# A change to a kernel

A Trainium2 kernel in raw Bass. Each change is traced through the code before it is run; then its result is given, and at the end why.

## The inputs

From the reference program:

~~~python
kernel_name = 'mk_xattn_ffn_d1_seqx_r4_dd53a2'
~~~

The reference program's inputs, by name, type and shape:

~~~text
x: float32 [16, 100, 256]
ctx_1024: float32 [16, 361, 256]
L0_xattn_q_w: float32 [256, 256]
L0_xattn_q_b: float32 [256]
L0_xattn_k_w: float32 [256, 256]
L0_xattn_k_b: float32 [256]
L0_xattn_v_w: float32 [256, 256]
L0_xattn_v_b: float32 [256]
L0_xattn_o_w: float32 [256, 256]
L0_xattn_o_b: float32 [256]
L0_ffn_router_w: float32 [8, 256]
L0_ffn_gate_w: float32 [8, 1024, 256]
L0_ffn_up_w: float32 [8, 1024, 256]
L0_ffn_down_w: float32 [8, 256, 1024]
~~~

## The kernel

This version passes the check below. Parts that the changes do not touch are left out, as marked.

~~~python
from contextlib import ExitStack
import numpy as np
import concourse.bass as bass
from concourse import mybir
F32 = mybir.dt.float32
F32R = mybir.dt.float32r
BF16 = mybir.dt.bfloat16
I32 = mybir.dt.int32
U32 = mybir.dt.uint32
ALU = mybir.AluOpType
ACT = mybir.ActivationFunctionType
AX = mybir.AxisListType
B, S, D = 16, 100, 256
H, DH, WINDOW = 16, 16, 64
E, FF, TOPK = 8, 1024, 2
EPS = 1e-5
TOK = B * S
P = 128
DC = D // P
HC = H // DC
FC = FF // P
NPAIR = B // 2
PT = 2 * S
QH = 4
NQ = 2 * H // QH
GRP = 4
ROWS = 112
TILE = GRP * ROWS
MAXT = -(-TOK // TILE)
REGION = (MAXT + 1) * TILE
RW = D + 1
MAXTILES = TOPK * TOK // TILE + E
NEG = -1e30
WT = DC * FF
WC = WT // 2
WCH = 6
WE = 3 * WT
FIELD = 6
assert MAXTILES < 1 << FIELD
C_ID, C_ROPE = 0, 128
C_MASK = C_ROPE + 4 * S
C_HEAD = C_MASK + S
C_PAR = C_HEAD + HC
C_TRI = C_PAR + 2
C_ONE = C_TRI + 128
C_EXP = C_ONE + 128
C_BASE = C_EXP + E
C_THR = C_BASE + E
C_LT = C_THR + E * MAXT
C_ALL = C_LT + (E + 1) * E
def shape_constants():
# ... lines 52 to 70 left out
    c[:, C_THR:C_LT] = np.tile(np.where(np.arange(MAXT), TILE * np.arange(MAXT), -1), E)
# ... lines 72 to 76 left out
    col = np.arange(TILE)
    slot = np.broadcast_to(col % ROWS * GRP + col // ROWS + 1, (S, TILE)).astype(np.float32)
    return c, rows, pads, np.ascontiguousarray(slot)
def build(nc, x, ctxT, wT, bT, brow, rwT, ffw, consts, rownum, padrows, slotno, out):
    ctx = ExitStack()
    with ctx:
        def sb(name, shape, dt=F32):
            return ctx.enter_context(nc.sbuf_tensor(name, shape, dt))
        def bank(name):
            return ctx.enter_context(nc.psum_tensor(name, [P, 512], F32))
        def sem(name):
            return ctx.enter_context(nc.semaphore(name))
        att_ctx = ctx.enter_context(ExitStack())
        def att_sb(name, shape, dt=F32):
            return att_ctx.enter_context(nc.sbuf_tensor(name, shape, dt))
        slots = nc.dram_tensor("slots", (E * REGION, RW), F32, kind="Internal").ap()
# ... lines 93 to 129 left out
        before = sb("before", [S, 3, E], BF16)
# ... lines 131 to 134 left out
        wacc = sb("wacc", [S, E])
        credit = sb("credit", [1, 3 + GRP])
        table = sb("table", [1, 1])
        cnt = sb("cnt", [P, E])
# ... lines 139 to 147 left out
        plan = sb("plan", [1, E], I32)
        xin = sb("xin", [ROWS, GRP, RW])
        w_raw = sb("w_raw", [P, WE])
        w_hi0 = sb("w_hi0", [P, WE], F32R)
# ... lines 152 to 179 left out
        w_lo = [w_lo0, sb("w_lo1", [P, WE], F32R)]
        idnext = sb("idnext", [ROWS, GRP], I32)
        idnow = sb("idnow", [ROWS, GRP], I32)
        x_hi = sb("x_hi", [P, DC, TILE], F32R)
        x_lo = sb("x_lo", [P, DC, TILE], F32R)
        act = sb("act", [P, 2, TILE])
        h_sb = sb("h_sb", [P, 2, TILE])
        h_hi = sb("h_hi", [P, FC, TILE], F32R)
        h_lo = sb("h_lo", [P, FC, TILE], F32R)
        y_sb = sb("y_sb", [ROWS, GRP, D])
        yT = sb("yT", [P, DC, TILE])
        b_small = bank("b_small")
        b_proj = bank("b_proj")
        b_o = bank("b_o")
# ... lines 194 to 198 left out
        b_xt = [b_proj, b_pv]
        b_y = [b_o, b_small]
        def rank_bank(i):
            return b_pt if i == NPAIR - 2 else b_small
        wq, wk, wv, wo = (attw[:, n] for n in range(4))
        def tiles_of(engine, e):
            mask = (1 << FIELD) - 1
            word = engine.value_load(plan[0:1, bass.ds(e, 1)], min_val=0, max_val=(1 << 2 * FIELD) - 1)
            lo, hi = (engine.snap((word >> n * FIELD) & mask if n else word & mask) for n in range(2))
            return lo, hi, engine.snap((hi - 1) & mask)
        def wpart(w):
            return (w[:, 0:WT].rearrange("p (c f) -> p c f", c=DC),
                    w[:, WT:2 * WT].rearrange("p (c f) -> p c f", c=DC),
                    w[:, 2 * WT:3 * WT].rearrange("p (f d) -> p f d", d=D))
# ... lines 213 to 300 left out
        s_hlo = sem("s_hlo")
        s_down = sem("s_down")
        s_y = sem("s_y")
        s_yT = sem("s_yT")
        s_yt = sem("s_yt")
# ... lines 306 to 309 left out
        def tokens(i):
            return slice(i * PT, (i + 1) * PT)
        @block.sync
        def _(sp):
            def load_rows(n, lo, hi):
                sp.dma_start(ctx_all[:, :, lo * PT:hi * PT], ctxT[:, :, lo * PT:hi * PT]).then_inc(s_ctx[n], 16)
                sp.dma_start(x_all[:, 2 * lo:2 * hi, :], x[2 * lo:2 * hi].rearrange("b s d -> s b d")
                             ).then_inc(s_x[n], 16)
# ... lines 318 to 328 left out
            def key_blocks(i):
                sp.wait_ge(s_krot, i + 1)
                if i >= 2:
                    sp.wait_ge(s_s, NQ * (i - 1))
                for c in range(0 if i else 1, DC):
                    for h in range(HC):
                        r = slice(h * DH, (h + 1) * DH)
                        sp.dma_start(kblk[r, i % 2, c, h, :],
                                     krot[r, 2 * c:2 * c + 2, :].rearrange("p b s -> p (b s)")
                                     ).then_inc(s_kblk[c], 16)
            def store_x2(i):
                sp.wait_ge(s_x2, i + 1)
                sp.dma_start(out[tokens(i), :].rearrange("(b s) d -> s b d", b=2),
                             x_all[:, 2 * i:2 * i + 2, :]).then_inc(s_out, 16)
            def second_weights(k):
                sp.wait_ge(s_wlo, k + 1)
                sp.dma_start(w_raw[:, k * WC:(k + 1) * WC],
                             ffw[1][:, k * WC:(k + 1) * WC]).then_inc(s_raw[k], 16)
# ... lines 347 to 364 left out
            sp.dma_start(xin[:, :, :].rearrange("p g w -> p (g w)"),
                         slots[0:TILE, :].rearrange("(p g) w -> p (g w)", g=GRP)).then_inc(s_early, 16)
            store_x2(NPAIR - 1)
            def write_tail(e):
                n = sp.value_load(counti[0:1, e:e + 1], min_val=0, max_val=TOK)
                row = nc.s_assert_within(n + e * REGION, 0, E * REGION - TILE)
                sp.dma_start(slots[bass.ds(row, TILE), :].rearrange("(p g) w -> p (g w)", g=GRP),
                             padrows.rearrange("(p g) w -> p (g w)", g=GRP)).then_inc(s_tails[e % 2], 16)
            sp.wait_ge(s_tail, 1)
            write_tail(0)
# ... lines 375 to 377 left out
            def load(e, t, lo):
                sp.wait_ge(s_xt[DC - 1], t + 1)
                sp.wait_ge(s_id, t + 1)
                row = nc.s_assert_within(e * REGION + (t - lo) * TILE, 0, E * REGION - TILE)
                sp.dma_start(xin[:, :, :].rearrange("p g w -> p (g w)"),
                             slots[bass.ds(row, TILE), :].rearrange("(p g) w -> p (g w)", g=GRP)
                             ).then_inc(s_in, 16)
            sp.wait_ge(s_first, 1)
# ... lines 386 to 406 left out
            sp.dma_start(xin[:, :, :].rearrange("p g w -> p (g w)"),
                         slots[0:TILE, :].rearrange("(p g) w -> p (g w)", g=GRP)).then_inc(s_in, 16)
            added = sp.to_reg(16 * GRP * total)
            sp.wait_ge(s_pad, 16)
            sp.wait_ge(s_out, 16 * NPAIR)
            sp.wait_ge(s_add, added)
        @block.tensor
        def _(pe):
            def quad(n):
                return n // (H // QH), n % (H // QH)
            def scores(i, n):
                N = NQ * i + n
# ... lines 419 to 423 left out
                if N == 0:
                    pe.wait_ge(s_setup, 2)
                    pe.wait_ge(s_kblk[c], 16 * QH)
                elif n in (0, HC // QH) or N == 1:
                    pe.wait_ge(s_kblk[c], 16 * HC * (i + 1))
                if N >= 3:
# ... lines 430 to 436 left out
            def probs_transpose(N):
                pe.wait_ge(s_p, N + 1)
                if N:
                    pe.wait_ge(s_pTc, N)
                for h in range(QH):
                    m = pe.transpose(b_pt[0:S, h * S:(h + 1) * S], probs[:, N % 3, h, :], ident[0:S, 0:S])
                m.then_inc(s_pT, 1)
# ... lines 444 to 459 left out
            def xn_transpose(i):
                if i == 0:
                    pe.wait_ge(s_cst, 16)
                pe.wait_ge(s_xn, i + 1)
                small_free()
                for b in range(2):
                    for c in range(DC):
                        m = pe.transpose(b_small[:, (2 * c + b) * S:(2 * c + b + 1) * S],
                                         xn[:, b, c * P:(c + 1) * P], ident[0:S, 0:S])
                m.then_inc(s_xnT, 1)
                small_use(s_xnTc, i + 1)
            last_small = []
            def small_free():
                if last_small:
                    pe.wait_ge(*last_small[0])
            def small_use(s, v):
                last_small[:] = [(s, v)]
            def project(i, w, rhs, done):
                for c in range(DC):
                    for k in range(DC):
                        m = pe.matmul(b_proj[:, c * PT:(c + 1) * PT], w[:, k, c * P:(c + 1) * P], rhs(k),
                                      start=(k == 0), stop=(k == DC - 1))
                m.then_inc(done, 1)
            def k_project(i):
                if i == 0:
                    pe.wait_ge(s_wk, 32)
                pe.wait_ge(s_ctx[min(i, 2)], 16)
                if i >= 1:
                    pe.wait_ge(s_vc, i)
                project(i, wk, lambda k: ctx_all[:, k, tokens(i)], s_k)
            def q_project(i):
                if i == 0:
                    pe.wait_ge(s_wq, 16)
                pe.wait_ge(s_xnTc, i + 1)
                pe.wait_ge(s_kc, i + 1)
                project(i, wq, lambda k: xnT[:, k, :], s_q)
            def v_project(i):
                if i == 0:
                    pe.wait_ge(s_w, 16 * 4)
                pe.wait_ge(s_qc, i + 1)
                for b in range(2):
                    for k in range(DC):
                        t = i * PT + b * S
                        m = pe.matmul(b_proj[0:S, b * D:(b + 1) * D], ctx_all[:, k, t:t + S], wv[:, k, :],
                                      start=(k == 0), stop=(k == DC - 1))
                m.then_inc(s_v, 1)
            def den_transpose(r):
                pe.wait_ge(s_rx, r + 1)
                small_free()
                for c in range(DC):
                    m = pe.transpose(b_small[:, c * S:(c + 1) * S],
                                     rdenx[:, c * HC:(c + 1) * HC, :].rearrange("p h d -> p (h d)"),
                                     ident[0:S, 0:S])
                m.then_inc(s_rT, 1)
                small_use(s_rTc, r + 1)
            def o_project(r):
                i, b = divmod(r, 2)
                pe.wait_ge(s_att, r + 1)
                if b == 0 and i:
                    pe.wait_ge(s_x2, i)
                if r == 2 * NPAIR - 1:
                    pe.wait_ge(s_x2a, 1)
                for k in range(DC):
                    m = pe.matmul(b_o[0:S, b * D:(b + 1) * D], att[:, b, k, :], wo[:, k, :],
                                  start=(k == 0), stop=(k == DC - 1))
                m.then_inc(s_o, 1)
# ... lines 526 to 538 left out
            def route_logits(i):
                pe.wait_ge(s_x2Tc, i + 1)
                small_free()
                for b in range(2):
                    for c in range(DC):
                        m = pe.matmul(b_small[0:S, b * E:(b + 1) * E], xn2T[:, b, c, :], rw_sb[:, c, :],
                                      start=(c == 0), stop=(c == DC - 1))
                m.then_inc(s_lg, 1)
                small_use(s_lgc, i + 1)
# ... lines 548 to 570 left out
            def warm(count):
                for _ in range(count):
                    pe.matmul(b_s[0][0:S, 0:QH * S], ident_bf[0:S, 0:S], mask_bf[0:S].rearrange("p h s -> p (h s)"),
                              start=True, stop=True)
            def early_tile(c):
                pe.wait_ge(s_early, 16)
                for g in range(GRP):
                    pe.matmul(b_xt[c][:, g * ROWS:(g + 1) * ROWS], xin[:, g, c * P:(c + 1) * P],
                              ident[0:ROWS, 0:ROWS], is_transpose=True, start=(g == 0), stop=False,
                              skip_group_check=True)
            def late_rows(i, halves=range(2)):
                last = i == NPAIR - 1
                pe.wait_ge(s_xrl, i - NPAIR + 3)
                k = i - NPAIR + 2
                for b in halves:
                    pe.wait_ge(s_hotA if b else s_hot, k + 1)
                    for c in range(DC):
                        for rows in (xr_hi, xr_lo):
                            m = pe.matmul(b_xt[c][:, 0:TILE], rows[:, i % 2, b, c * P:(c + 1) * P],
                                          onehot[:, 2 * k + b, :],
                                          start=False, stop=(last and b == 1 and rows is xr_lo),
                                          skip_group_check=True)
                        if last and b == 1:
                            m.then_inc(s_xt[c], 1)
            def idle(count):
                for _ in range(count):
                    pe.matmul(b_s[0][:, 0:QH * S], blank[:, 0:P], blank[:, :], start=True, stop=True)
            pe.wait_ge(s_blank, 1)
            idle(16)
            for i in range(-1, NPAIR + 2):
                cur, nxt, prv, old = 0 <= i < NPAIR, i + 1 < NPAIR, 0 <= i - 1 < NPAIR, 0 <= i - 2
                for n in range(NQ):
                    N = NQ * i + n
# ... lines 604 to 611 left out
                    if n == 5 and 0 <= i - 2 < NPAIR:
                        ranks(i - 2)
                    if n == 5 and i == NPAIR:
                        early_tile(0)
                    if n == 2 and prv and i < NPAIR:
                        den_transpose(2 * i - 1)
                    if n == 0 and 0 <= i - 2 < NPAIR - 1:
                        x2_transpose(i - 2)
                    if n == 0 and i == NPAIR + 1:
                        warm(1)
                    if n == (4 if i == 0 else 3) and nxt:
                        if i < 0:
                            idle(3)
                        q_project(i + 1)
                        if i < 0:
                            idle(6)
                    if 0 <= N - 2 < NQ * NPAIR:
                        probs_transpose(N - 2)
                    if n == 1 and i == NPAIR:
                        den_transpose(2 * i - 1)
                    if n == 6 and cur:
                        den_transpose(2 * i)
                    if n == 0 and prv:
                        o_project(2 * i - 2)
                    if n == 6 and nxt:
                        v_project(i + 1)
                    if n == (0 if i < 1 else 1) and nxt:
                        k_project(i + 1)
                    if n == (2 if i == 0 else 1) and nxt:
                        if i < 0:
                            idle(10)
                        xn_transpose(i + 1)
                    if n == 3 and prv:
                        o_project(2 * i - 1)
                    if n % 4 in (0, 1) and 0 <= N - 3 < NQ * NPAIR:
                        values(N - 3)
                    if n == 2 and 0 <= i - 2 < NPAIR:
                        route_logits(i - 2)
                    if n == 2 and i == NPAIR:
                        warm(4)
                    if n == 2 and i == NPAIR + 1:
                        early_tile(1)
                        late_rows(NPAIR - 2, (0,))
                        warm(1)
            pe.wait_ge(s_rkc, NPAIR - 1)
            for k, counts in enumerate((before[:, 0, :], chosen[:, 0, :], chosen[:, 1, :])):
                m = pe.matmul(b_pt[:, 0:E], ones_bf[0:S, :], counts, start=(k == 0), stop=(k == 2))
            m.then_inc(s_cnt, 1)
            late_rows(NPAIR - 2, (1,))
            warm(2)
            late_rows(NPAIR - 1)
            pe.wait_ge(s_wpair, NPAIR)
            for k, part in enumerate((wacc[:, :], whalf[:, 0, :], whalf[:, 1, :])):
                m = pe.matmul(b_o[:, 0:E], cst[0:S, C_ONE:C_ONE + P], part, start=(k == 0), stop=(k == 2))
            m.then_inc(s_wsum, 1)
            def tile_transpose(t):
                pe.wait_ge(s_in, 16 * t)
                for c in range(DC):
                    for g in range(GRP):
                        m = pe.transpose(b_xt[c][:, g * ROWS:(g + 1) * ROWS], xin[:, g, c * P:(c + 1) * P],
                                         ident[0:ROWS, 0:ROWS])
                    m.then_inc(s_xt[c], 1)
            def hidden(par, t, f):
                cols = slice(f * P, (f + 1) * P)
                for which, banks, done in ((0, b_gate, s_gate), (1, b_up, s_up)):
                    wh, wl = wpart(w_hi[par])[which], wpart(w_lo[par])[which]
                    o = banks[f % 2][:, 0:TILE]
                    for c in range(DC):
                        if f == 0 and which == 0:
                            pe.wait_ge(s_xhi, DC * t + c + 1)
                        pe.matmul(o, wl[:, c, cols], x_hi[:, c, :], start=(c == 0), stop=False)
                        pe.matmul(o, wh[:, c, cols], x_hi[:, c, :], start=False, stop=False)
                        if f == 0 and which == 0:
                            pe.wait_ge(s_xlo, DC * t + c + 1)
                        m = pe.matmul(o, wh[:, c, cols], x_lo[:, c, :], start=False, stop=(c == DC - 1))
                    m.then_inc(done, 1)
            def project_down(par, t, f, groups=range(GRP)):
                pe.wait_ge(s_hlo, FC * t + f + 1)
                if f == 0:
                    pe.wait_ge(s_y, GRP * t + GRP)
                wh, wl = wpart(w_hi[par])[2], wpart(w_lo[par])[2]
                for g in groups:
                    o = b_y[g // 2][0:ROWS, g % 2 * D:(g % 2 + 1) * D]
                    for k, (left, right) in enumerate(((h_hi, wh), (h_hi, wl), (h_lo, wh))):
                        m = pe.matmul(o, left[:, f, g * ROWS:(g + 1) * ROWS], right[:, f, :],
                                      start=(f == 0 and k == 0 and g % 2 == 0), stop=(f == FC - 1 and k == 2),
                                      skip_group_check=True)
                    if f == FC - 1 and g % 2:
                        m.then_inc(s_down, 1)
            def columns_down(e, par, t, f, chunks=range(DC)):
                pe.wait_ge(s_hlo, FC * t + f + 1)
                if e == 0 and f == FC // 2:
                    pe.wait_ge(s_wlo, WCH)
                if f == 0:
                    pe.wait_ge(s_y, GRP * t + GRP)
                wh, wl = wpart(w_hi[par])[2], wpart(w_lo[par])[2]
                for c in chunks:
                    for k, (left, right) in enumerate(((wh, h_hi), (wl, h_hi), (wh, h_lo))):
                        m = pe.matmul(b_y[c][:, 0:TILE], left[:, f, c * P:(c + 1) * P], right[:, f, :],
                                      start=(f == 0 and k == 0), stop=(f == FC - 1 and k == 2))
                    if f == FC - 1:
                        m.then_inc(s_down, 1)
            def output_transpose(t):
                pe.wait_ge(s_yT, DC * t + DC)
                for g in range(GRP):
                    for c in range(DC):
                        m = pe.transpose(b_xt[g // 2][0:ROWS, g % 2 * D + c * P:g % 2 * D + (c + 1) * P],
                                         yT[:, c, g * ROWS:(g + 1) * ROWS], ident[:, :])
                    if g % 2:
                        m.then_inc(s_yt, 1)
            def block(t, e, par, last, lo):
                for f in range(FC):
                    if f >= 2:
                        pe.wait_ge(s_h, FC * t + f - 1)
                    if f == FC - 1 and not last:
                        tile_transpose(t + 1)
                    hidden(par, t, f)
                    if f == 0:
                        output_transpose(lo if last else t)
                    if f >= 3 and last:
                        project_down(par, t, f - 3)
                    elif f >= 3:
                        columns_down(e, par, t, f - 3)
                if not last:
                    for c in range(DC):
                        for f in range(FC - 3, FC):
                            columns_down(e, par, t, f, (c,))
                    return
                for f in range(FC - 3, FC - 1):
                    project_down(par, t, f, range(2))
                project_down(par, t, FC - 1, range(2))
                for f in range(FC - 3, FC - 1):
                    project_down(par, t, f, range(2, GRP))
                project_down(par, t, FC - 1, range(2, GRP))
                tile_transpose(t + 1)
            warm(2)
            pe.wait_ge(s_first, 1)
            for e in range(E):
                lo, hi, _ = tiles_of(pe, e)
                pe.wait_ge(s_wlo, WCH * (e + 1) if e else WCH - 1)
                with pe.Fori(lo, hi) as t:
                    block(t, e, e % 2, e == E - 1, lo)
        @block.scalar
        def _(act_e):
            a = act_e
            a.dma_start(attw[:, 1], wT[:, 1]).then_inc(s_wk, 16)
            a.dma_start(attb[:, :, :], bT).then_inc(s_wk, 16)
            a.dma_start(attw[:, 0], wT[:, 0]).then_inc(s_wq, 16)
            a.wait_ge(s_blank, 1)
            nc.scalar.activation(table[:, :], blank[0:1, 0:1], ACT.Exp)
            def evac_proj(i, which, ready, done):
                a.wait_ge(ready, i + 1)
                if i >= 1:
                    a.wait_ge(s_krot if which else s_qrot, i)
                for c in range(DC):
                    m = nc.scalar.activation(proj[:, which, 2 * c:2 * c + 2, :],
                                             b_proj[:, c * PT:(c + 1) * PT].rearrange("p (b s) -> p b s", b=2),
                                             ACT.Identity, bias=attb[:, which, c:c + 1])
                m.then_inc(done, 1)
            def den_copy(r):
                a.wait_ge(s_rT, r + 1)
                if r >= 1:
                    a.wait_ge(s_att, r)
                nc.scalar.copy(rdenT[:, :, :].rearrange("p c s -> p (c s)"),
                               b_small[:, 0:DC * S]).then_inc(s_rTc, 1)
            def xn_copy(i):
                a.wait_ge(s_xnT, i + 1)
                if i >= 1:
                    a.wait_ge(s_q, i)
                nc.scalar.copy(xnT[:, :, :].rearrange("p c t -> p (c t)"),
                               b_small[:, 0:DC * PT]).then_inc(s_xnTc, 1)
            def x2_copy(i):
                a.wait_ge(s_x2T, i + 1)
                if i >= 1:
                    a.wait_ge(s_lg, i)
                nc.scalar.copy(xn2T[:, :, :, :].rearrange("p b c s -> p (b c s)"),
                               b_small[:, 0:DC * PT]).then_inc(s_x2Tc, 1)
            def top_exponentials(i):
                a.wait_ge(s_dl, i + 1)
                if i >= 2:
                    a.wait_ge(s_wpair, i - 1)
                nc.scalar.activation(etop[:, i % 2], delta[:, i % 2], ACT.Exp).then_inc(s_et, 1)
            def near_columns(i):
                k = i - NPAIR + 2
                a.wait_ge(s_here, k + 1)
                a.wait_ge(s_slot, 16)
                nc.scalar.activation(onehot[:, 2 * k + 1, :], slot_sb[:, :], ACT.Abs, bias=here[:, 1:2], scale=-1.0
                                     ).then_inc(s_abs, 1)
                a.wait_ge(s_abs, k + 1)
                nc.scalar.activation(onehot[:, 2 * k + 1, :], onehot[:, 2 * k + 1, :], ACT.Relu, bias=1.0, scale=-1.0
                                     ).then_inc(s_hotA, 1)
            def rows_high(i):
                a.wait_ge(s_xr, i + 1)
                nc.scalar.copy(xr_hi[:, i % 2], xrow[:, i % 2, :, 0:D]).then_inc(s_xrh, 1)
            def weights_high(e, par, k):
                a.wait_ge(s_raw[k], 16 * (e + 2))
                cols = slice(k * WC, (k + 1) * WC)
                nc.scalar.copy(w_hi[1 - par][:, cols], w_raw[:, cols]).then_inc(s_whi, 1)
            a.wait_ge(s_wk, 32)
            for i in range(-1, NPAIR + 2):
                cur, nxt, prv = 0 <= i < NPAIR, i + 1 < NPAIR, 0 <= i - 1 < NPAIR
                for n in range(NQ):
                    N = NQ * i + n
                    if n == 2 and prv:
                        den_copy(2 * i - 1)
                    if n == 6 and cur:
                        den_copy(2 * i)
                    if 0 <= N - 2 < NQ * NPAIR:
                        M = N - 2
                        a.wait_ge(s_pT, M + 1)
                        if M >= 3:
                            a.wait_ge(s_pv, M - 2)
                        nc.scalar.copy(probsT[:, M % 3].rearrange("p h s -> p (h s)"),
                                       b_pt[0:S, 0:QH * S]).then_inc(s_pTc, 1)
                    if n == 5 and 0 <= i - 2 < NPAIR:
                        top_exponentials(i - 2)
                    if n == 2 and i == NPAIR:
                        rows_high(NPAIR - 2)
                    if n == 0 and 0 <= i - 2 < NPAIR:
                        x2_copy(i - 2)
                    if n == 0 and i == NPAIR + 1:
                        rows_high(NPAIR - 1)
                        near_columns(NPAIR - 2)
                    if cur:
                        a.wait_ge(s_max, N + 1)
                        if N >= 3:
                            a.wait_ge(s_pT, N - 2)
                        r = 2 * i + n // 4
                        if n % 4 == 0 and r >= 2:
                            a.wait_ge(s_rx, r - 1)
                        for h in range(QH):
                            k = n % 4 * QH + h
                            m = nc.scalar.activation(probs[:, N % 3, h, :], b_s[N % 3][0:S, h * S:(h + 1) * S],
                                                     ACT.Exp, bias=negmax[:, N % 4, h:h + 1],
                                                     accum_out=psums[:, r % 2, k:k + 1])
                        m.then_inc(s_p, 1)
                    if n == 2 and 0 <= i - 2 < WCH:
                        weights_high(-1, 1, i - 2)
                    if n == (2 if i == 0 else 1) and nxt:
                        xn_copy(i + 1)
                    if n == (0 if i < 0 else 1) and nxt:
                        evac_proj(i + 1, 1, s_k, s_kc)
                    if n == 0 and i < 0:
                        a.wait_ge(s_cst, 16)
                        nc.scalar.copy(ident_bf[:, :], cst[:, C_ID:C_ID + P]).then_inc(s_setup, 1)
                        nc.scalar.copy(mask_bf[:, :, :], cst[:, C_MASK:C_MASK + S].unsqueeze(1)
                                       .to_broadcast([P, QH, S])).then_inc(s_setup, 1)
                    if n == (3 if i == 0 else 2) and nxt:
                        evac_proj(i + 1, 0, s_q, s_qc)
            near_columns(NPAIR - 1)
            def x_high(t):
                for c in range(DC):
                    a.wait_ge(s_xt[c], t + 1 + c)
                    nc.scalar.copy(x_hi[:, c, :], b_xt[c][:, 0:TILE]).then_inc(s_xhi, 1)
            def silu(t, f):
                a.wait_ge(s_gate, FC * t + f + 1)
                nc.scalar.activation(act[:, f % 2, :], b_gate[f % 2][:, 0:TILE], ACT.Silu).then_inc(s_act, 1)
            def hidden_high(t, f):
                a.wait_ge(s_h, FC * t + f + 1)
                nc.scalar.copy(h_hi[:, f, :], h_sb[:, f % 2, :]).then_inc(s_hhi, 1)
            def reload(e, k):
                a.wait_ge(s_wlo, WCH * (e + 1) + k + 1)
                a.dma_start(w_raw[:, k * WC:(k + 1) * WC],
                            ffw[e + 2][:, k * WC:(k + 1) * WC]).then_inc(s_raw[k], 16)
            def take_output(t, e):
                a.wait_ge(s_idnow, t + 1)
                a.wait_ge(s_mean, 1)
                for n in range(GRP):
                    if n % 2 == 0:
                        a.wait_ge(s_down, 2 * t + n // 2 + 1)
                    nc.scalar.activation(y_sb[:, n, :], b_y[n // 2][0:ROWS, n % 2 * D:(n % 2 + 1) * D],
                                         ACT.Copy, scale=meanw[0:ROWS, e:e + 1]).then_inc(s_y, 1)
            def take_columns(t, e):
                a.wait_ge(s_mean, 1)
                for c in range(DC):
                    a.wait_ge(s_down, DC * t + c + 1)
                    nc.scalar.activation(yT[:, c, :], b_y[c][:, 0:TILE], ACT.Copy, scale=meanw[:, e:e + 1]
                                         ).then_inc(s_yT, 1)
            def take_rows(t):
                a.wait_ge(s_idnow, t)
                for n in range(GRP // 2):
                    a.wait_ge(s_yt, 2 * t + n + 1)
                    nc.scalar.copy(y_sb[:, 2 * n:2 * n + 2, :].rearrange("p g d -> p (g d)"), b_xt[n][0:ROWS, :]
                                   ).then_inc(s_y, 2)
            def step(t, e, par, split, again, follow):
                for f in range(FC):
                    silu(t, f)
                    hidden_high(t, f)
                    if f == 0 and follow:
                        take_rows(t)
                    if split and f < WCH:
                        weights_high(e, par, f)
                    if split and again and 1 <= f <= WCH:
                        reload(e, f - 1)
                if e == E - 1:
                    take_output(t, e)
                a.wait_ge(s_up, FC * (t + 1))
                x_high(t + 1)
                if e < E - 1:
                    take_columns(t, e)
            def expert(e, par, again):
                lo, hi, end = tiles_of(a, e)
                step(lo, e, par, True, again, e > 0)
                with a.If(end - lo), a.Fori(lo + 1, hi) as t:
                    step(t, e, par, False, False, True)
            def last_expert(e, par):
                lo, hi, end = tiles_of(a, e)
                step(lo, e, par, False, False, True)
                with a.If(end - lo), a.Fori(lo + 1, hi) as t:
                    step(t, e, par, False, False, False)
            x_high(0)
            nc.scalar.activation(table[:, :], cst[0:1, C_ONE:C_ONE + 1], ACT.Silu)
            a.wait_ge(s_first, 1)
            for e in range(E - 1):
                expert(e, e % 2, e + 2 < E)
            last_expert(E - 1, 1)
        @block.vector
        def _(v):
            V = nc.vector
            links = [0]
            def link(ins):
                links[0] += 1
                ins.then_inc(dve, 1)
                v.wait_ge(dve, links[0])
            def bc(ap, shape):
                return ap.to_broadcast(shape)
            V.memset(blank[:, :], 0.0).then_inc(s_blank, 1)
            link(V.memset(before[:, :, :], 0.0))
            def norm_stats(src, st, m, done):
                for b in range(2):
                    V.bn_stats(st[:, b, :], src[:, b, :]).then_inc(dve, 1)
                    links[0] += 1
                v.wait_ge(dve, links[0])
                for b in range(2):
                    ins = V.bn_aggr(m[:, b, :], st[:, b, :])
                ins.then_inc(done, 1)
            def xn_stats(i):
                v.wait_ge(s_x[min(i, 2)], 16)
                norm_stats(x_all[:, 2 * i:2 * i + 2, :], stats, mv, s_var)
            def xn_write(i):
                v.wait_ge(s_rstd, i + 1)
                if i:
                    v.wait_ge(s_xnT, i)
                for b in range(2):
                    ins = V.tensor_scalar(xn[:, b, :], x_all[:, 2 * i + b, :], mv[:, b, 0:1], rstd[:, b:b + 1],
                                          ALU.subtract, ALU.mult)
                ins.then_inc(s_xn, 1)
            rope = cst[:, C_ROPE:C_ROPE + 4 * S].rearrange("p (t s) -> p t s", t=4)
            def rotate(i, which, ready, o, done):
                v.wait_ge(ready, i + 1)
                src, sw = proj[:, which], swap[:, which]
                link(V.stream_shuffle(sw, src, [p ^ (DH // 2) for p in range(32)]))
                V.tensor_tensor(src, src, bc(rope[:, 2 * which:2 * which + 1, :], [P, 2 * DC, S]), ALU.mult)
                link(V.tensor_tensor(sw, sw, bc(rope[:, 2 * which + 1:2 * which + 2, :], [P, 2 * DC, S]), ALU.mult))
                V.tensor_tensor(o, src, sw, ALU.add).then_inc(done, 1)
            def k_rotate(i):
                if i:
                    for q in s_kblk:
                        v.wait_ge(q, 16 * HC * i)
                rotate(i, 1, s_kc, krot[:, :, :], s_krot)
            def small_constants():
                v.wait_ge(s_cst2, 16)
                V.tensor_copy(tri_bf[:, :], cst[:, C_TRI:C_TRI + P]).then_inc(s_setup2, 1)
                V.tensor_copy(ones_bf[:, :], cst[:, C_ONE:C_ONE + P]).then_inc(s_setup2, 1)
            def first_key_blocks(half):
                v.wait_ge(s_krot, 1)
                v.wait_ge(s_zero, 3)
                for h in range(half * QH, (half + 1) * QH):
                    V.tensor_scalar(kblk[:, 0, 0, h, :], krot[:, 0:2, :].rearrange("p b s -> p (b s)"),
                                    cst[:, C_HEAD + h:C_HEAD + h + 1], None, ALU.mult).then_inc(s_kblk[0], 16)
            def q_rotate(i):
                if i >= 2:
                    v.wait_ge(s_s, NQ * (i - 1))
                rotate(i, 0, s_qc, qrot[:, i % 2], s_qrot)
            def v_write(i):
                v.wait_ge(s_v, i + 1)
                if i >= 2:
                    v.wait_ge(s_pv, NQ * (i - 1))
                V.tensor_tensor(v_sb[:, i % 2], b_proj[0:S, 0:2 * D].rearrange("p (b d) -> p b d", b=2),
                                bc(biasrow[:, 0:1, :], [S, 2, D]), ALU.add).then_inc(s_vc, 1)
            def den(r):
                v.wait_ge(s_p, 4 * r + 4)
                link(V.reciprocal(rden[:, r % 2, :], psums[:, r % 2, :]))
                if r:
                    v.wait_ge(s_rT, r)
                V.tensor_copy(rdenx[:, :, :], bc(rden[:, r % 2, :].unsqueeze(2), [S, H, DH])).then_inc(s_rx, 1)
# ... lines 998 to 1010 left out
            def residual(i):
                v.wait_ge(s_o, 2 * i + 2)
                xs = x_all[:, 2 * i:2 * i + 2, :]
                v.wait_ge(s_xob, i + 1)
                ins = V.tensor_tensor(xs, b_o[0:S, 0:2 * D].rearrange("p (b d) -> p b d", b=2), xs, ALU.add)
                ins.then_inc(s_x2, 1)
                v.wait_ge(s_x2, i + 1)
                norm_stats(xs, stats2, mv2, s_var2)
# ... lines 1019 to 1034 left out
            def rows_write(i):
                v.wait_ge(s_rstd2, i + 1)
                if i >= 2:
                    v.wait_ge(s_scat[i % 2], 16 * TOPK * 2 * (i // 2))
                for b in range(2):
                    V.tensor_copy(xrow[:, i % 2, b, D:RW].bitcast(I32), rows_sb[0:S, 2 * i + b:2 * i + b + 1])
                    ins = V.tensor_scalar(xrow[:, i % 2, b, 0:D], x_all[:, 2 * i + b, :], mv2[:, b, 0:1],
                                          rstd2[:, b:b + 1], ALU.subtract, ALU.mult)
                ins.then_inc(s_xr, 1)
            def choose(i):
                v.wait_ge(s_lg, i + 1)
                V.tensor_copy(logits[:, :, :].rearrange("p b e -> p (b e)"), b_small[0:S, 0:2 * E]).then_inc(s_lgc, 1)
                v.wait_ge(s_lgc, i + 1)
                for b in range(2):
                    V.max(top[:, i, b, :], logits[:, b, :]).then_inc(dve, 1)
                    links[0] += 1
                v.wait_ge(dve, links[0])
                for b in range(2):
                    V.max_index(topi[:, b, :], top[:, i, b, :], logits[:, b, :]).then_inc(dve, 1)
                    links[0] += 1
            def choose_masks(i):
                v.wait_ge(dve, links[0])
                link(V.tensor_copy(choice[:, :, :].rearrange("p k b -> p b k"), topi[:, :, 0:TOPK]))
                m = sel[:, i]
                if i < NPAIR - 1:
                    V.tensor_copy(before[:, 0, :], before[:, 2, :])
                link(V.tensor_tensor(m, bc(cst[0:S, C_EXP:C_EXP + E].unsqueeze(1), [S, 4, E]),
                                     bc(choice[:, :, :].rearrange("p k b -> p (k b)").unsqueeze(2), [S, 4, E]),
                                     ALU.is_equal))
            def last_counts():
                m = sel[:, NPAIR - 1]
                V.tensor_tensor(chosen[:, :, :], m[:, 0:2, :], m[:, 2:4, :], ALU.add).then_inc(s_ch, 1)
            def choose_counts(i):
                m = sel[:, i]
                link(V.tensor_tensor(chosen[:, :, :], m[:, 0:2, :], m[:, 2:4, :], ALU.add))
                link(V.tensor_tensor(before[:, 1, :], before[:, 0, :], chosen[:, 0, :], ALU.add))
                V.tensor_tensor(before[:, 2, :], before[:, 1, :], chosen[:, 1, :], ALU.add).then_inc(s_ch, 1)
            def places(i):
                v.wait_ge(s_rk, i + 1)
                V.tensor_tensor(place[:, :, :], rank_bank(i)[0:S, 0:2 * E].rearrange("p (b e) -> p b e", b=2),
                                bc(cst[0:S, C_BASE:C_BASE + E].unsqueeze(1), [S, 2, E]), ALU.add
                                ).then_inc(s_rkc, 1)
                v.wait_ge(s_rkc, i + 1)
            def destinations(i):
                m = sel[:, i]
                for k in range(TOPK):
                    ins = V.tensor_tensor(placed[:, 2 * k:2 * k + 2, :], m[:, 2 * k:2 * k + 2, :], place[:, :, :], ALU.mult)
                link(ins)
                link(V.tensor_reduce(dest[:, :], placed[:, :, :], AX.X, ALU.add))
                if i >= 2:
                    v.wait_ge(s_scat[i % 2], 16 * TOPK * 2 * (i // 2))
                V.tensor_copy(desti[:, i % 2, :], dest[:, :]).then_inc(s_dest, 1)
            def rows_low(i):
                v.wait_ge(s_xrh, i - NPAIR + 3)
                V.tensor_tensor(xr_lo[:, i % 2], xrow[:, i % 2, :, 0:D], xr_hi[:, i % 2], ALU.subtract
                                ).then_inc(s_xrl, 1)
            def here_columns(i):
                v.wait_ge(s_rk, i + 1)
                if i == NPAIR - 1:
                    v.wait_ge(s_ch, NPAIR)
                    v.wait_ge(s_abs, 1)
                V.scalar_tensor_tensor(out=here[:, :],
                                       in0=rank_bank(i)[0:S, 0:2 * E].rearrange("p (b e) -> p b e", b=2)[:, :, 0],
                                       scalar=1.0, in1=chosen[:, :, 0], op0=ALU.add, op1=ALU.mult
                                       ).then_inc(s_here, 1)
            def hot_column(i):
                k = i - NPAIR + 2
                v.wait_ge(s_here, k + 1)
                v.wait_ge(s_slot, 16)
                V.tensor_tensor(onehot[:, 2 * k, :], slot_sb[:, :], bc(here[:, 0:1], [S, TILE]), ALU.is_equal
                                ).then_inc(s_hot, 1)
            def top_differences(i):
                if i >= 2:
                    v.wait_ge(s_et, i - 1)
                if i < NPAIR - 1:
                    V.tensor_tensor(delta[:, i % 2].rearrange("p k b -> p b k"), top[:, i, :, 0:TOPK],
                                    bc(top[:, i, :, 0:1], [S, 2, TOPK]), ALU.subtract).then_inc(s_dl, 1)
                    return
                for b in range(2):
                    ins = V.tensor_scalar(delta[:, i % 2, :, b], top[:, i, b, 0:TOPK], top[:, i, b, 0:1],
                                          rstd2[:, b:b + 1], ALU.subtract, ALU.mult)
                ins.then_inc(s_dl, 1)
            def weights_low(e, par, k):
                v.wait_ge(s_whi, WCH * (e + 1) + k + 1)
                cols = slice(k * WC, (k + 1) * WC)
                V.tensor_tensor(w_lo[1 - par][:, cols], w_raw[:, cols], w_hi[1 - par][:, cols],
                                ALU.subtract).then_inc(s_wlo, 1)
            for n, free in enumerate((s_xt[DC - 1], s_id, s_id) + (s_y,) * GRP):
                V.memset(credit[:, n:n + 1], 0.0).then_inc(free, 1)
            V.memset(yT[:, :, :].rearrange("p c t -> p (c t)"), 0.0).then_inc(s_yT, DC)
# ... lines 1125 to 1132 left out
            for i in range(-1, NPAIR + 2):
                cur, nxt, prv, old = 0 <= i < NPAIR, i + 1 < NPAIR, 0 <= i - 1 < NPAIR, 0 <= i - 2
                for n in range(NQ):
                    N = NQ * i + n
# ... lines 1137 to 1211 left out
            def x_low(t):
                for c in range(DC):
                    v.wait_ge(s_xhi, DC * t + c + 1)
                    V.tensor_tensor(x_lo[:, c, :], b_xt[c][:, 0:TILE], x_hi[:, c, :], ALU.subtract).then_inc(s_xlo, 1)
            def take_ids(t):
                v.wait_ge(s_in, 16 * t)
                V.tensor_copy(idnext[:, :], xin[:, :, D:RW].rearrange("p g w -> p (g w)").bitcast(I32)
                              ).then_inc(s_id, 1)
            def gated(t, f):
                v.wait_ge(s_up, FC * t + f + 1)
                v.wait_ge(s_act, FC * t + f + 1)
                V.tensor_tensor(h_sb[:, f % 2, :], b_up[f % 2][:, 0:TILE], act[:, f % 2, :], ALU.mult).then_inc(s_h, 1)
            def hidden_low(t, f):
                v.wait_ge(s_hhi, FC * t + f + 1)
                V.tensor_tensor(h_lo[:, f, :], h_sb[:, f % 2, :], h_hi[:, f, :], ALU.subtract).then_inc(s_hlo, 1)
            def step(t, e, par, split):
                for f in range(FC):
                    gated(t, f)
                    hidden_low(t, f)
                    if split and f < WCH:
                        weights_low(e, par, f)
                    if f == FC - 2:
                        v.wait_ge(s_idnow, t + 1)
                        take_ids(t + 1)
                x_low(t + 1)
            def expert(e, par):
                lo, hi, end = tiles_of(v, e)
                step(lo, e, par, True)
                with v.If(end - lo), v.Fori(lo + 1, hi) as t:
                    step(t, e, par, False)
            def last_expert(e, par):
                lo, hi, _ = tiles_of(v, e)
                with v.Fori(lo, hi) as t:
                    step(t, e, par, False)
# ... lines 1246 to 1258 left out
        def _(g):
            G = nc.gpsimd
# ... lines 1261 to 1264 left out
            def inverse_deviation(i, var, m, v_e, o, done, used):
                g.wait_ge(var, i + 1)
                if i:
                    g.wait_ge(used, i)
                G.tensor_scalar(v_e[:, :], m[:, :, 1], EPS, None, ALU.add).then_inc(pool_self, 1)
                ps[0] += 1
                g.wait_ge(pool_self, ps[0])
                G.tensor_tensor(o[:, :], v_e[:, :], eps_exp[0:S, :], ALU.pow).then_inc(done, 1)
            def pool_link(ins):
                ins.then_inc(pool_self, 1)
                ps[0] += 1
                g.wait_ge(pool_self, ps[0])
# ... lines 1277 to 1297 left out
            def scatter(i, columns=range(TOPK * 2)):
                g.wait_ge(s_dest, i + 1)
                if i == 0:
                    g.wait_ge(s_pre, 16)
                if i == NPAIR - 2:
                    g.wait_ge(s_early, 16)
                for c in columns:
                    G.indirect_dma_start(slots, bass.IndirectOffsetOnAxis(desti[:, i % 2, c:c + 1], 0),
                                         xrow[:, i % 2, c % 2, :], None).then_inc(s_scat[i % 2], 16)
# ... lines 1307 to 1330 left out
            G.dma_start(idnext[:, :].bitcast(F32),
                        slots[0:TILE, D:RW].rearrange("(p g) w -> p (g w)", g=GRP),
                        allow_slow_non_contiguous=True).then_inc(s_ids0, 16)
            g.wait_ge(s_ids0, 16)
# ... lines 1335 to 1339 left out
            with g.Fori(0, total) as t:
                taken, added = g.to_reg(t + 2), g.to_reg(16 * GRP * (t + 1))
                copied, groups = g.to_reg(t + 1), [g.to_reg(GRP * (t + 1) + 1 + n) for n in range(GRP)]
                g.wait_ge(s_first, 1)
                g.wait_ge(s_id, taken)
                G.tensor_copy(idnow[:, :], idnext[:, :]).then_inc(s_idnow, 1)
                g.wait_ge(s_first, 1)
                g.wait_ge(s_idnow, copied)
                for n in range(GRP):
                    g.wait_ge(s_first, 1)
                    g.wait_ge(s_y, groups[n])
                    G.indirect_dma_start(out, bass.IndirectOffsetOnAxis(idnow[:, n:n + 1], 0), y_sb[:, n, :], None,
                                         bounds_check=TOK + TILE - 1, oob_is_err=True,
                                         compute_op=ALU.add).then_inc(s_add, 16)
                g.wait_ge(s_first, 1)
                g.wait_ge(s_add, added)
def kernel(**inputs):
    import concourse.bacc as _bacc
    from concourse.bass_utils import run_bass_kernel_spmd as _run
    def arr(n):
        return np.asarray(inputs[n])
    def chunks(w):
        t = np.swapaxes(w, -1, -2)
        t = t.reshape(t.shape[:-2] + (t.shape[-2] // P, P, t.shape[-1]))
        return np.ascontiguousarray(np.swapaxes(t, -3, -2))
# ... lines 1365 to 1376 left out
    args = [nc.dram_tensor(f"in_{k}", a.shape, mybir.dt.from_np(a.dtype), kind="ExternalInput").ap()
            for k, a in host.items()]
    out = nc.dram_tensor("out_0", (TOK + TILE, D), F32, kind="ExternalOutput").ap()
# ... lines 1380 to 1383 left out
~~~

## The check

Each version is built for the chip and then run in the instruction-level simulator with its race detector on. The run must end, and the outputs must be finite and agree with the reference within bounds. A version can fail by a data race, a semaphore race, a deadlock, NaN or inf, wrong values, a read of memory that it has not written, or a refusal by the build. The simulator fills memory that was never written with NaN and refuses most reads of bytes that still belong to an earlier tile.

## Change 1, to the kernel above

~~~diff
--- before.py
+++ after.py
@@ -691,12 +691,12 @@
                     pe.wait_ge(s_y, GRP * t + GRP)
                 wh, wl = wpart(w_hi[par])[2], wpart(w_lo[par])[2]
                 for g in groups:
-                    o = b_y[g // 2][0:ROWS, g % 2 * D:(g % 2 + 1) * D]
+                    o = b_y[g % 2][0:ROWS, g // 2 * D:(g // 2 + 1) * D]
                     for k, (left, right) in enumerate(((h_hi, wh), (h_hi, wl), (h_lo, wh))):
                         m = pe.matmul(o, left[:, f, g * ROWS:(g + 1) * ROWS], right[:, f, :],
-                                      start=(f == 0 and k == 0 and g % 2 == 0), stop=(f == FC - 1 and k == 2),
+                                      start=(f == 0 and k == 0 and g < 2), stop=(f == FC - 1 and k == 2),
                                       skip_group_check=True)
-                    if f == FC - 1 and g % 2:
+                    if f == FC - 1:
                         m.then_inc(s_down, 1)
             def columns_down(e, par, t, f, chunks=range(DC)):
                 pe.wait_ge(s_hlo, FC * t + f + 1)
@@ -710,7 +710,7 @@
                         m = pe.matmul(b_y[c][:, 0:TILE], left[:, f, c * P:(c + 1) * P], right[:, f, :],
                                       start=(f == 0 and k == 0), stop=(f == FC - 1 and k == 2))
                     if f == FC - 1:
-                        m.then_inc(s_down, 1)
+                        m.then_inc(s_down, GRP // DC)
             def output_transpose(t):
                 pe.wait_ge(s_yT, DC * t + DC)
                 for g in range(GRP):
@@ -728,21 +728,18 @@
                     hidden(par, t, f)
                     if f == 0:
                         output_transpose(lo if last else t)
-                    if f >= 3 and last:
-                        project_down(par, t, f - 3)
-                    elif f >= 3:
+                    if f >= 5 and last:
+                        project_down(par, t, f - 5)
+                    elif f >= 3 and not last:
                         columns_down(e, par, t, f - 3)
                 if not last:
                     for c in range(DC):
                         for f in range(FC - 3, FC):
                             columns_down(e, par, t, f, (c,))
                     return
-                for f in range(FC - 3, FC - 1):
-                    project_down(par, t, f, range(2))
-                project_down(par, t, FC - 1, range(2))
-                for f in range(FC - 3, FC - 1):
-                    project_down(par, t, f, range(2, GRP))
-                project_down(par, t, FC - 1, range(2, GRP))
+                for g in range(GRP):
+                    for f in range(FC - 5, FC):
+                        project_down(par, t, f, (g,))
                 tile_transpose(t + 1)
             warm(2)
             pe.wait_ge(s_first, 1)
@@ -877,14 +874,13 @@
                 a.wait_ge(s_idnow, t + 1)
                 a.wait_ge(s_mean, 1)
                 for n in range(GRP):
-                    if n % 2 == 0:
-                        a.wait_ge(s_down, 2 * t + n // 2 + 1)
-                    nc.scalar.activation(y_sb[:, n, :], b_y[n // 2][0:ROWS, n % 2 * D:(n % 2 + 1) * D],
+                    a.wait_ge(s_down, GRP * t + n + 1)
+                    nc.scalar.activation(y_sb[:, n, :], b_y[n % 2][0:ROWS, n // 2 * D:(n // 2 + 1) * D],
                                          ACT.Copy, scale=meanw[0:ROWS, e:e + 1]).then_inc(s_y, 1)
             def take_columns(t, e):
                 a.wait_ge(s_mean, 1)
                 for c in range(DC):
-                    a.wait_ge(s_down, DC * t + c + 1)
+                    a.wait_ge(s_down, GRP * t + GRP // DC * (c + 1))
                     nc.scalar.activation(yT[:, c, :], b_y[c][:, 0:TILE], ACT.Copy, scale=meanw[:, e:e + 1]
                                          ).then_inc(s_yT, 1)
             def take_rows(t):
~~~

### Trace

1. The diff, hunk by hunk.
 - `project_down`: group g moves from bank `b_y[g // 2]`, half `g % 2`, to bank `b_y[g % 2]`, half `g // 2`. `start` becomes true for g < 2, and `s_down` rises once per group.
 - `columns_down`: the final increment of `s_down` becomes `GRP // DC`, which is 2.
 - `block`: on the last expert the down projection trails the hidden step by 5 instead of 3. The tail runs g outermost and f in 3..7 innermost.
 - `take_output`: waits `GRP * t + n + 1` per group and reads the new bank and half.
 - `take_columns`: waits `GRP * t + 2 * (c + 1)`.

2. Placement. D = 256, a bank holds 512 fp32 columns, and `b_y = [b_o, b_small]`. The new map is:
 - g=0: b_o columns 0:256
 - g=1: b_small columns 0:256
 - g=2: b_o columns 256:512
 - g=3: b_small columns 256:512

 `take_output` reads `b_y[n % 2][0:ROWS, n // 2 * D:(n // 2 + 1) * D]`, the same map. No output crosses a bank, so shapes and operands are legal.

3. Do the start flags lose a partial sum? At f=0 the call uses `groups=range(GRP)`, so the order is 0, 1, 2, 3. With g=0, k=0 the start clears the written-bits of b_o over 112 partitions, rounded to four quadrants. With g=1 the same happens to b_small. For g=2, k=0 has no start and finds clear bits in columns 256:512, so it overwrites, and k=1 and k=2 add. Group 0 already holds its three products and is not cleared again. g=3 behaves likewise in b_small. The Trainium skill's PSUM page allows exactly this idiom, with disjoint columns and one start per bank. The sums are right.

4. Is every f covered once? FC = 8. In the loop f=5, 6, 7 gives `project_down` for 0, 1, 2 with all groups. The tail gives 3, 4, 5, 6, 7 for each g. That is eight chunks per group, and `stop` falls at f=7. For non-last experts `elif f >= 3 and not last` keeps chunks 0..4, and the tail 5..7 is unchanged.

5. Counts of `s_down`. A non-last tile yields two increments of 2, and a last-expert tile four of 1. Both give 4 per tile, so the base is 4t. For t=0, `take_columns` waits 2 and then 4. For a tile t of the last expert, `take_output` waits 4t+1 to 4t+4. Could a different increment satisfy a wait? All of them come from the tensor queue, whose matmuls complete in program order. An increment of 2 has company in the passing code, as in `.then_inc(s_y, 2)`. These counts agree.

6. Does the longer lag deadlock or overwrite `h_hi`? The tail's first call, g=0, waits `s_hlo` up to `FC * t + 8`. That needs `gated(t, 7)`, which needs `hidden(par, t, 7)`, already issued before the tail. The vector engine also waits `s_idnow` at f=6, which comes from gpsimd copying ids for tile t and does not depend on this tile's down projection. `hidden_high(t + 1, 0)` waits `s_h` of the next tile, which follows that tile's hidden matmuls, queued behind the whole tail. No cycle appears, and no early overwrite of `h_hi` or `h_lo`.

7. Is the wait on `s_y` still ahead of everything it protects? `if f == 0: pe.wait_ge(s_y, GRP * t + GRP)` now runs at loop f=5. It still precedes the first write to both banks and also `tile_transpose(t + 1)`, which overwrites the `b_xt` banks read by `take_rows`. With lo as the first tile, `s_y` reaches 4 credits + 4·lo after `take_rows(lo)`. For lo+1 it reaches the next 4 after the four activations of `take_output(lo)`. Across tiles the banks are therefore ordered.

8. Within a tile, what orders a group's evacuation against later groups in the same bank? The tail is `for g in range(GRP): for f in range(FC - 5, FC): project_down(par, t, f, (g,))`. In detail:
 - g=0: 15 matmuls into b_o columns 0:256. The last one raises `s_down` to 4t+1.
 - ScalarE passes `a.wait_ge(s_down, GRP * t + n + 1)` with n=0 and starts reading b_o columns 0:256.
 - TensorE goes on with g=1, 15 matmuls into b_small, raising 4t+2.
 - TensorE then does g=2, 15 matmuls into b_o columns 256:512.

 Is there a wait between ScalarE's read for n=0 and TensorE's g=2? `project_down` has two waits. `s_hlo` at FC·t+4..FC·t+8 was already met by g=0. The `s_y` wait is under `f == 0`, and the tail's f is 3..7. So TensorE never learns that n=0 has been read before it writes the same bank again.

9. Does disjointness of columns close it? The Trainium skill's PSUM page states that a TensorE write and a ScalarE read in the same bank and quadrant at once is a collision, at different addresses and with disjoint columns too. It says guarding goes by bank and quadrant, not address. Both accesses cover partitions 0:112, so all quadrants coincide. The gap of 15 matmuls for g=1 is only elapsed time. ScalarE may be late. No semaphore bounds it.

10. The second pair: n=1 reads b_small columns 0:256 once `s_down` is 4t+2, while g=3 writes b_small columns 256:512 after g=2. The same gap is open. In the removed code the tail finished g=0 and g=1, both in b_o, before `s_down` allowed a read of b_o, and then wrote only b_small. Bank separation came from that placement, and no wait replaces it. The kernel elsewhere guards halves of a bank: `o_project` has `pe.wait_ge(s_x2a, 1)` before the second half of b_o for the last row. Its reader, `last_residual`, is left out, so this is only supporting evidence.

11. Forecast. Values, start bits, counts and progress all hold. The fault is the unordered pair in step 8, ScalarE reading b_o for group 0 against TensorE writing b_o for group 2, repeated for groups 1 and 3 in b_small. The absence of order is certain on every run of the last expert's block; actual overlap in time is only possible. A detector that judges by ordering at bank level should report it as a PSUM bank conflict. One that judges by bytes or by elapsed time alone could let it through.

Verdict before the run: it fails with a data race (chance of passing: 17 in 100).

### Result

The version failed with a data race.

~~~text
PsumBankConflict: PSUM bank conflict (core 0): Activation READ(b_o) and the earlier PE WRITE(b_o) both use PSUM bank 2, partitions 0-31, and nothing orders them: the earlier instruction is PE instruction #2162 and engine Activation is only synchronized with PE instructions through #2143.
Prior Instruction I-4016 :  PE Matmult wait:S[s_hlo]>=R[PE_tmp_3911] out=[dt.float32@b_o_set+256:[[512, 112], [1, 256]]] in=[dt.float32r@w_hi1_set+5120:[[6144, 128], [1, 256]], dt.float32r@h_hi_set+2016:[[3584, 128], [1, 112]]] start_tensor_calc=False stop_tensor_calc=False tile_size=(128, 128) tile_position=(0, 0) 
Current Instruction I-6514 : ACT Activation wait:S[s_down]>=R[Activation_tmp_6511] out=[dt.float32@y_sb_set:[[1024, 112], [1, 256]]] in=[dt.float32@b_o_set:[[512, 112], [1, 256]], 0, dt.float32@meanw_set+7:[[8, 112], [1, 1]], 0] func=ActivationFunctionType.Copy  update:S[s_y]++1
~~~

## Trying a fix

Step 8 found it. PE #2162 writes `b_o+256` from `h_hi_set+2016`, which is group 2, f=4. I-6514 is `take_output`'s n=0 read into `y_sb_set`, tied to PE only through #2143. Step 10's pair in `b_small` needs the same wait.

~~~diff
--- before.py
+++ after.py
@@ -739,4 +739,6 @@
                     return
                 for g in range(GRP):
+                    if g >= 2:
+                        pe.wait_ge(s_y, GRP * t + GRP + g - 1)
                     for f in range(FC - 5, FC):
                         project_down(par, t, f, (g,))
~~~

`s_y` stands at 4t+4 before `take_output(t)`, so 4t+5 and 4t+6 mean that n=0 and n=1 have been read. Groups 2 and 3 now wait for exactly these. Both reads need only `s_down` 4t+1 and 4t+2, raised earlier, and `s_idnow`, so no cycle forms. The remaining risk is a check that objects to reading a bank whose other half holds an unfinished sum. Chance of passing: 88 in 100.

The patched version passed the check.

The run confirms that the two waits satisfy the check and let the run end; the patched version was not run on a chip. They cure the fault and give up only the overlap of groups 2 and 3 with the reads they now follow. The wait for g=3 was not tested alone. The forecast's "need only" is false: `take_output` also has `a.wait_ge(s_mean, 1)`, besides the work queued before it.

## Why change 1 failed

The deciding rule is the Trainium skill's PSUM page: accesses by two engines to one bank and quadrant must be kept apart by a semaphore, whatever their columns. Before the change, both halves of a bank were finished before `s_down` rose for it. On the chip an overlap raises `PSUM_COLLISION`, and the colliding read mostly returns wrong data; how often the two would overlap here was not measured.

The trace in hindsight. Steps 8 and 9 decided it, and they hold. Step 11 left open whether the detector judges at bank level; it does, since disjoint halves of one bank were reported. The message does not name the `b_small` pair of step 10; the patched version guards it too. The patched version keeps the placement, start flags, counts and lag of five, which supports steps 3 to 7 in the simulator. The remark on `o_project` in step 10 leaned on the left-out `last_residual` and was marked as supporting only.

To carry over. When accumulation groups are re-spread so that two of them share a PSUM bank and a 32-partition quadrant of it, and each is evacuated as soon as it ends, check that the matmul queue waits for the first group's read before any write of the second group there that comes after the increment which releases that read; disjoint columns and intervening matmuls are not an order.
